# A change to a kernel

A Trainium2 kernel in raw Bass. Each change is traced through the code before it is run; then its result is given, and at the end why.

## The inputs

From the reference program:

~~~python
kernel_name = 'mk_seq_preln_d1_jaxref_r8_c0f7f3'
~~~

The reference program's inputs, by name, type and shape:

~~~text
L0_attn_x: float32 [4, 512, 128]
L0_attn_W_rvk: float32 [384, 128]
L0_attn_W_out: float32 [128, 128]
L0_attn_time_decay: float32 [128]
L0_attn_time_first: float32 [128]
L0_ffn_Wqkv: float32 [6, 128, 3072]
L0_ffn_q_scale: float32 [6, 64]
L0_ffn_k_scale: float32 [6, 64]
L0_ffn_Wo: float32 [6, 1024, 128]
L0_ffn_ln_g: float32 [6, 128]
L0_ffn_ln_b: float32 [6, 128]
L0_ffn_W1: float32 [6, 128, 682]
L0_ffn_b1: float32 [6, 682]
L0_ffn_W2: float32 [6, 341, 128]
L0_ffn_b2: float32 [6, 128]
~~~

## The kernel

This version passes the check below. Parts that the changes do not touch are left out, as marked.

~~~python
from contextlib import ExitStack
import numpy as np
import concourse.bass as bass
from concourse import mybir
F32 = mybir.dt.float32
F32R = mybir.dt.float32r
BF16 = mybir.dt.bfloat16
I32 = mybir.dt.int32
ALU = mybir.AluOpType
ACT = mybir.ActivationFunctionType
AX = mybir.AxisListType
P = 128
BATCH, SEQ = 4, 512
DEPTH, HEADS, DH, WINDOW = 6, 16, 64, 32
INNER = HEADS * DH
NBLK = SEQ // P
NWIN = P // WINDOW
ITEMS = DEPTH * BATCH
BLOCKS = ITEMS * NBLK
# ... lines 20 to 27 left out
NHID = len(HID)
# ... lines 29 to 32 left out
def shape_constants():
# ... lines 34 to 40 left out
    power = (t - SEQ // 2) / np.float32(WINDOW // 2)
# ... lines 42 to 50 left out
    q = np.arange(P)[:, None] % WINDOW
    j = np.arange(2 * WINDOW)[None, :]
    own = np.where((j >= q) & (j <= q + WINDOW), 0.0, MASKED)
    first = np.where(j < WINDOW, MASKED, own)
# ... lines 55 to 60 left out
def need(eng, sem, value, most=None):
    value = value if most is None else min(value, most)
    if value > 0:
        eng.wait_ge(sem, value)
# ... lines 65 to 115 left out
def build(nc, x, w_rvk, w_out, time_decay, time_first, w_qkv, q_scale, k_scale, w_o, ln_g, ln_b,
          w_1, b_1, w_2, b_2, ident_in, center_in, rot_in, mask_in, out):
    x_res_dram = nc.dram_tensor("x_res_scratch", (P, BATCH, SEQ), F32, kind="Internal").ap()
    with ExitStack() as whole:
# ... lines 120 to 123 left out
        bank = [whole.enter_context(nc.psum_tensor(f"bank{i}", [P, 512], F32)) for i in range(6)]
        wide = whole.enter_context(nc.psum_tensor("wide", [P, 2, 512], F32))
# ... lines 126 to 143 left out
def time_mixing(nc, weights, w_qkv, bank, x, w_rvk, w_out, time_decay, time_first, q_scale, k_scale,
# ... lines 145 to 148 left out
    with ExitStack() as ctx:
# ... lines 150 to 268 left out
        def _(dve):
# ... lines 270 to 343 left out
            def residual(b):
                if not finished_here(b):
                    return
                p = b % 2
                dve.wait_ge(o_ready, b + 1)
                dve.wait_ge(xt_evac, 2 * b + 2)
                need(dve, stored[p], 16 * (b // 2))
                need(dve, cen_ready, b - 1)
                dve.tensor_tensor(x_res[:, p], bank[5][:], x_t[:, b], ALU.add).then_inc(res_ready, 1)
# ... lines 353 to 384 left out
            for b in range(BATCH):
                scan_state(b)
                residual(b - 1)
# ... lines 388 to 479 left out
        def _(pe):
            def turn_x(b):
# ... lines 482 to 485 left out
                for j in range(NBLK):
                    mm = pe.transpose(bank[0][:, j * P:(j + 1) * P], xn[:, b * NBLK + j, :], ident[:])
                mm.then_inc(xt_ready, 1)
                pe.wait_ge(loaded_x[b], 16)
                need(pe, xt_evac, 2 * b)
                for j in range(NBLK):
                    mm = pe.transpose(bank[1][:, j * P:(j + 1) * P], x_nat[:, b * NBLK + j, :], ident[:])
                mm.then_inc(xt_ready, 1)
# ... lines 494 to 503 left out
            def centre(b):
# ... lines 505 to 512 left out
                for j in range(NBLK):
                    mm = pe.matmul(bank[7][:, j:j + 1], xsq[:, p, j * P:(j + 1) * P], mean_col[:], start=True, stop=True)
                mm.then_inc(st_ready, 1)
# ... lines 516 to 521 left out
            def widen(b):
# ... lines 523 to 525 left out
                for j in range(NBLK):
                    mm = pe.transpose(bank[7][:, j * P:(j + 1) * P],
                                      rstd2[:, b % 2, j:j + 1].to_broadcast([P, P]), ident[:])
                mm.then_inc(bc_ready, 1)
            pe.wait_ge(loaded_w, 32)
            for j in range(3):
                mm = pe.transpose(bank[7][:, j * P:(j + 1) * P], w_rvk_nat[:, j, :], ident[:])
            mm.then_inc(w_t_ready, 1)
# ... lines 534 to 550 left out
def transformer(nc, bank, wide, weights, w_qkv, q_scale, k_scale, w_o, w_1, w_2, ident, center, mean_col, x_state, vecs, qk_rows,
# ... lines 552 to 556 left out
    STEPS = BLOCKS + TAIL_STEPS
    PAD = WINDOW
    NORMS = QK_CHUNKS * HPC
    N_CONST = 9
    HELD = ITEMS - 2
    SINES = 3
    FIRST_SPLIT = 3 * NBLK
    with ExitStack() as ctx:
# ... lines 565 to 600 left out
        projected, qk_turned, scored, p_turned = sems("projected", 6), sems("qk_turned", 4), sem("scored"), sems("p_turned", 2)
# ... lines 602 to 609 left out
        v_taken, squared, qk_taken = sems("v_taken", 2), sems("squared", 4), sems("qk_taken", 4)
        exp_done, p_taken, o_taken = sems("exp_done", 2), sems("p_taken", 2), sems("o_taken", 2)
        xs_copied, xs2_ready, cen_taken = sem("xs_copied"), sem("xs2_ready"), sem("cen_taken")
        xn_ready, gelu_done = sem("xn_ready"), sem("gelu_done")
        added, normed, xs_ready = sems("added", 4), sems("normed", 4), sem("xs_ready")
        raw_used, tables_ready = weights.raw_used, weights.tables_ready
        def live(g):
            return 0 <= g < BLOCKS
        def real(item):
            return 0 <= item < ITEMS
        def layer_of(item):
            return item // BATCH
        def last(item):
            return ITEMS - BATCH <= item < ITEMS
        def batch_slot(item):
            return x_state[:, item % BATCH, :]
        def gate_bank(m, j):
            if m == HELD:
                return bank[1]
            return bank[(6, 1, 3)[j]] if m == ITEMS - 1 else bank[5]
        def up_bank(m, j):
            if m == HELD:
                return bank[0]
            return bank[(4, 0, 2)[j]] if m == ITEMS - 1 else bank[4]
        def gated_of(m, j):
            if m == HELD and j > 0:
                return probs[:, 0, j - 1, :]
# ... lines 637 to 642 stand in the diff
            return g + 1 if live(g) else BLOCKS + 1
        def bank_of(c):
            return bank[c % 2]
        block = ctx.enter_context(nc.Block())
        @block.sync
        def _(sp):
            def move_v(g):
                if not live(g):
                    return
                item, t = divmod(g, NBLK)
                sp.wait_ge(v_taken[0], g + 1)
                sp.wait_ge(v_taken[1], g + 1)
                sp.dma_start(v[PAD:P, t, 0, :, :], v[0:P - PAD, t, 1, :, :]).then_inc(v_moved[t], 16)
                if t > 0:
                    sp.dma_start(v[0:PAD, t, 0, :, :], v[P - PAD:P, t - 1, 1, :, :]).then_inc(v_moved[t], 16)
            def load_w_o(layer):
                need(sp, wo_done, BATCH * NBLK * (layer - 1))
                sp.dma_start(w_o_s[:, layer % 2, :, :], w_o[layer].rearrange("(p r) n -> r p n", r=P)).then_inc(w_o_loaded, 16)
            def load_w_1(layer):
                sp.wait_ge(raw_used, W_CHUNKS * (layer + 1))
                sp.dma_start(weights.raw[:].rearrange("p a c -> p (a c)")[:, 0:2 * DIM_INNER], w_1[layer]).then_inc(w_1_loaded, 16)
            def load_w_2(layer):
                need(sp, y_ready, BATCH * layer)
                sp.dma_start(w_2_s[:, 0:2, :], w_2[layer, 0:2 * P].rearrange("(j r) n -> r j n", r=P)).then_inc(w_2_loaded, 16)
                sp.dma_start(w_2_s[0:HID[2], 2, :], w_2[layer, 2 * P:]).then_inc(w_2_loaded, 16)
# ... lines 668 to 684 left out
            def behind_scores(step):
                need(sp, scored, 2 * (step - 1), 2 * BLOCKS)
# ... lines 687 to 723 left out
        def _(pool):
# ... lines 725 to 736 left out
            def normalise(g, c):
                if not live(g):
                    return
                pool.wait_ge(rooted, g + 1)
                pool.wait_ge(added[c], g + 1)
                view = qk[:, g % 2, c, :].rearrange("p (h d) -> p h d", d=DH)
                pool.tensor_tensor(view, view, rnorm[:, g % 2, c * HPC:(c + 1) * HPC].unsqueeze(2)
                                   .to_broadcast([P, HPC, DH]), ALU.mult).then_inc(normed[c], 1)
# ... lines 745 to 758 left out
            for step in range(STEPS):
# ... lines 760 to 783 left out
                normalise(step - 1, 3)
# ... lines 785 to 787 left out
                normalise(step - 1, 0)
# ... lines 789 to 795 left out
                normalise(step - 1, 2)
# ... lines 797 to 805 left out
                normalise(step - 1, 1)
# ... lines 807 to 817 left out
        def _(dve):
# ... lines 819 to 881 left out
            def maximum(g, r):
                if not live(g):
                    return
                dve.wait_ge(scored, 2 * (g + 1))
                dve.tensor_reduce(row_max[:, r, :], bank[4 + r][:].rearrange("p (s k) -> p s k", k=2 * WINDOW),
                                  AX.X, ALU.max).then_inc(maxed[r], 1)
            def shift(g, r):
                if not live(g):
                    return
                dve.wait_ge(maxed[r], g + 1)
                need(dve, p_turned[r], g - 1)
                dve.tensor_tensor(probs[:, g % 2, r, :].rearrange("p (s k) -> p s k", k=2 * WINDOW),
                                  bank[4 + r][:].rearrange("p (s k) -> p s k", k=2 * WINDOW),
                                  row_max[:, r, :].unsqueeze(2).to_broadcast([P, HPC, 2 * WINDOW]),
                                  ALU.subtract).then_inc(shifted[r], 1)
            def normalise(g, m):
                if not live(g):
                    return
                sums = wide[:, :, 0:4 * (DH + 1)].rearrange("p w (s d) -> p w s d", d=DH + 1)
                dve.wait_ge(weighed[m], 2 * (g + 1))
                dve.reciprocal(row_sum[:, m, :, :].unsqueeze(3), sums[:, :, :, DH:DH + 1]).then_inc(inverted[m], 1)
                dve.wait_ge(inverted[m], g + 1)
                need(dve, o_turned[m], g)
                dve.tensor_tensor(o[:, m, :, :, :], sums[:, :, :, 0:DH],
                                  row_sum[:, m, :, :].unsqueeze(3).to_broadcast([P, 2, 4, DH]),
                                  ALU.mult).then_inc(o_normed[m], 1)
            def residual(g):
                if not live(g):
                    return
                item, t = divmod(g, NBLK)
                cols = slice(P * t, P * (t + 1))
                dve.wait_ge(wo_done, g + 1)
                dve.tensor_tensor(x1[:, item % 2, cols], bank[4][:, 0:P], batch_slot(item)[:, cols],
                                  ALU.add).then_inc(x1_done, 1)
# ... lines 916 to 933 left out
                dve.wait_ge(rstd_wide, m + 1)
                dve.wait_ge(cen_taken, 2 * (m + 1))
                need(dve, up_ready, NHID * m)
                dve.scalar_tensor_tensor(xn[:], xc[:], vecs[:, LN_G, layer_of(m):layer_of(m) + 1], bank[4][:],
                                         ALU.mult, ALU.mult).then_inc(xn_scaled, 1)
            def gate(m, j):
                if not real(m):
                    return
                n = HID[j]
                dve.wait_ge(gelu_done, NHID * m + j + 1)
                dve.wait_ge(up_ready, NHID * m + j + 1)
                need(dve, y_ready, m)
                dve.scalar_tensor_tensor(hidden[0:n, j, :], up_bank(m, j)[0:n, :],
                                         vecs[0:n, B1_UP + j, layer_of(m):layer_of(m) + 1],
                                         gated_of(m, j)[0:n, :], ALU.add, ALU.mult).then_inc(hidden_ready, 1)
            def finish_item(m):
                if not real(m):
                    return
                dve.wait_ge(y_ready, m + 1)
                dve.wait_ge(x1_done, NBLK * (m + 1))
                if last(m):
                    dve.wait_ge(x1_full, m % BATCH + 1)
                dve.scalar_tensor_tensor(batch_slot(m), bank[5][:], vecs[:, B2, layer_of(m):layer_of(m) + 1],
                                         x1[:, m % 2, :], ALU.add, ALU.add).then_inc(x2_done, 1)
# ... lines 958 to 963 stand in the diff
                rotate(step, 0)
                if step == BLOCKS + 4:
                    gate(HELD, 2)
                if t == 0:
                    scale_xn(item - 2)
                if step == BLOCKS + 4:
                    finish_item(HELD)
# ... lines 971 to 978 stand in the diff
                if step == 1:
                    late_state()
                maximum(step - 2, 0)
                maximum(step - 2, 1)
                shift(step - 2, 0)
                sum_squares(step, 0)
                shift(step - 2, 1)
                rotate(step, 2)
                residual(step - 3)
                sum_squares(step, 1)
                rotate(step, 3)
                if t == 0 and not held:
                    gate(item - 2, 0)
                if step == BLOCKS + 3:
                    gate(HELD, 1)
                if t == 3:
                    take_var(item - 1)
                sum_squares(step, 2)
                if t == 1 and not held:
                    finish_item(item - 2)
                sum_squares(step, 3)
                if step == 0:
                    late_var()
                normalise(step - 2, 0)
        @block.scalar
        def _(act):
# ... lines 1005 to 1020 left out
            def take_v(g, n):
# ... lines 1022 to 1029 left out
                act.copy(v[:, t, 1, n * HPC:(n + 1) * HPC, 0:DH],
                         bank_of(c)[:].rearrange("p (h d) -> p h d", d=DH)).then_inc(v_taken[n], 1)
# ... lines 1032 to 1036 left out
                act.activation(squares[:, c % 2, :], bank_of(Q0 + c)[:], ACT.Square).then_inc(squared[c], 1)
            def take_qk(g, c):
                if not live(g):
                    return
                t = g % NBLK
                act.wait_ge(qk_turned[c], g + 1)
                need(act, scored, 2 * g)
                pairs = slice(4 * (c % 2), 4 * (c % 2) + 4)
                dst = q_t[:, pairs, :] if c < 2 else k_t[:, pairs, PAD + P * t:PAD + P * (t + 1)]
                act.copy(dst, bank[2 + c % 2][:].rearrange("p (h d) -> p h d", d=P)).then_inc(qk_taken[c], 1)
            def exponentiate(g, r):
                if not live(g):
                    return
                act.wait_ge(shifted[r], g + 1)
                act.activation(probs[:, g % 2, r, :], probs[:, g % 2, r, :], ACT.Exp, scale=QK_SCALE).then_inc(exp_done[r], 1)
            def take_probs(g, r):
                if not live(g):
                    return
                act.wait_ge(p_turned[r], g + 1)
                need(act, weighed[1], 2 * g)
                act.copy(p_t[:, r, :, :], bank[2 + r][:].rearrange("p (s q) -> p s q", q=P)).then_inc(p_taken[r], 1)
            def take_o(g, m):
                if not live(g):
                    return
                act.wait_ge(o_turned[m], g + 1)
# ... lines 1062 to 1068 stand in the diff
                act.wait_ge(x1_done, NBLK * (m + 1))
                need(act, centred, m)
                act.copy(xs2[0:half, :], x1[0:half, m % 2, :]).then_inc(xs2_ready, 1)
                act.copy(xs2[half:P, 1:SEQ], x1[half:P, m % 2, 0:SEQ - 1]).then_inc(xs2_ready, 1)
            def take_centred(m):
                if not real(m):
                    return
                act.wait_ge(centred, m + 1)
                need(act, hidden_ready, NHID * m if m < ITEMS - 1 else NHID * HELD + 1)
                if m < ITEMS - 1:
                    need(act, up_ready, NHID * m)
                else:
                    act.wait_ge(xn_ready, m)
                act.activation(xsq[:], bank[5][:], ACT.Square).then_inc(cen_taken, 1)
                act.copy(xc[:], bank[5][:]).then_inc(cen_taken, 1)
            def late_centred():
                act.wait_ge(late.cen_ready, BATCH)
                act.activation(late.xsq, bank[6][:], ACT.Square).then_inc(late.cen_evac, 1)
                act.copy(late.xc, bank[6][:]).then_inc(late.cen_evac, 1)
            def bias_xn(m):
                if not real(m):
                    return
                act.wait_ge(xn_scaled, m + 1)
                bias = vecs[:, LN_B, layer_of(m):layer_of(m) + 1]
                act.activation(xn_hi[:], xn[:], ACT.Identity, bias=bias).then_inc(xn_copied, 1)
                act.wait_ge(xn_copied, 2 * m + 1)
                act.activation(xn[:], xn[:], ACT.Identity, bias=bias).then_inc(xn_copied, 1)
            def gelu(m, j):
                if not real(m):
                    return
                n = HID[j]
                act.wait_ge(gate_ready, NHID * m + j + 1)
                if j == 0:
                    act.wait_ge(var_done, m + 1)
                need(act, hidden_ready, NHID * m + j - (m == ITEMS - 1 and j > 0))
                if m == HELD and j > 0:
                    act.wait_ge(p_turned[j - 1], BLOCKS)
                act.activation(gated_of(m, j)[0:n, :], gate_bank(m, j)[0:n, :], ACT.Gelu,
                               bias=vecs[0:n, B1_GATE + j, layer_of(m):layer_of(m) + 1]).then_inc(gelu_done, 1)
            def take_out(m):
                if not last(m):
                    return
                b = m % BATCH
                act.wait_ge(out_turned, b + 1)
                if b < BATCH - 1:
                    need(act, out_stored, 16 * b)
                else:
                    act.wait_ge(summed[2], BLOCKS)
                act.copy(o_nat_of(b).rearrange("p j c -> p (j c)"), out_bank(m)[:]).then_inc(out_taken, 1)
            act.wait_ge(constants_ready, N_CONST)
            shift_tokens(0, 0)
            shift_tokens(0, 1)
# ... lines 1121 to 1126 stand in the diff
                    shift_tokens(item + 1, 0)
                if t == 3:
                    shift_tail(item - 1)
                if step == BLOCKS + 3:
                    gelu(HELD, 1)
                take_v(step, 0)
                take_qk(step - 2, 0)
                if t == 1 and not held:
                    gelu(item - 2, 2)
                if step == BLOCKS + 5:
                    take_out(HELD)
                take_qk(step - 2, 1)
                if t == 0:
                    bias_xn(item - 2)
                if t == 3:
                    take_centred(item - 1)
                if step == BLOCKS + 3:
                    gelu(HELD, 2)
                square(step, 0)
                take_o(step - 3, 0)
                square(step, 1)
                if step == 0:
                    late_centred()
                take_o(step - 3, 1)
                exponentiate(step - 2, 0)
                take_qk(step - 1, 3)
                exponentiate(step - 2, 1)
                if t == 0 and item > 0:
                    shift_tokens(item, 1)
                square(step, 2)
                take_probs(step - 2, 0)
                take_probs(step - 2, 1)
                if t == 2 and not held:
# ... lines 1160 to 1167 stand in the diff
        @block.tensor
        def _(pe):
            def lean(step, t):
                return 3 * NBLK <= step < BLOCKS and step % NBLK == t
            def project(g, c):
                if not live(g):
                    return
                item, t = divmod(g, NBLK)
                if t == 0:
                    pe.wait_ge(raw_used, W_CHUNKS * layer_of(item) + c + 1)
                if t % 2 == 0 and c == 0:
                    pe.wait_ge(xs_ready, 2 * item + t // 2 + 1)
                    if g == 0:
                        pe.wait_ge(constants_ready, N_CONST)
                if c == V0:
                    need(pe, squared[3], g)
                if c == Q0:
                    need(pe, v_taken[1], g)
                if c == Q1:
                    pe.wait_ge(v_taken[0], g + 1)
                if c >= K0:
                    pe.wait_ge(squared[c - 2 - Q0], g + 1)
                l_hi, l_lo = xs_hi[:, P * t:P * (t + 1)], xs_lo[:, P * t:P * (t + 1)]
                n = weights.slot(layer_of(item), c)
# ... lines 1192 to 1199 left out
            def late_variance():
                pe.wait_ge(late.cen_evac, 2 * BATCH - 1)
                for j in range(NBLK):
                    mm = pe.matmul(bank[7][:, j:j + 1], late.xsq[:, j * P:(j + 1) * P], mean_col[:], start=True, stop=True)
                mm.then_inc(late.st_ready, 1)
            def late_widen():
                pe.wait_ge(late.seeded, BATCH)
                pe.wait_ge(rooted, 1)
                for j in range(NBLK):
                    mm = pe.transpose(bank[7][:, j * P:(j + 1) * P],
                                      rnorm[:, 0, NORMS + j:NORMS + j + 1].to_broadcast([P, P]), ident[:])
                mm.then_inc(late.bc_ready, 1)
            def turn_qk(g, c, before, value):
                if not live(g):
                    return
                pe.wait_ge(normed[c], g + 1)
                if not (c == Q1 - Q0 and lean(g + 1, 2)):
                    need(pe, before, value)
                for j in range(4):
                    mm = pe.transpose(bank[2 + c % 2][:, j * P:(j + 1) * P],
                                      qk[:, g % 2, c, j * P:(j + 1) * P], ident[:])
                mm.then_inc(qk_turned[c], 1)
# ... lines 1222 to 1229 left out
            def score(g, step):
                if not live(g):
                    return
                item, t = divmod(step, NBLK)
                if not lean(step, 3):
                    for c in range(QK_CHUNKS):
                        pe.wait_ge(qk_taken[c], g + 1)
                    need(pe, x1_done, g - 1)
                    need(pe, shifted[0], g)
                    need(pe, shifted[1], g)
                if t == 0:
                    need(pe, xn_scaled, item - 1, ITEMS)
                if t == 1:
                    need(pe, hidden_ready, NHID * (item - 1), NHID * HELD)
                if t == 2:
                    need(pe, x2_done, item - 1, ITEMS)
                if t == 3:
                    need(pe, cen_taken, 2 * item, 2 * ITEMS)
                if t == 0:
                    need(pe, var_taken, item - 1, ITEMS)
                for h in range(4):
                    for r in range(2):
                        row = slice(DH * r, DH * (r + 1))
                        cuts = mask_cuts(step, 2 * h + r)
                        for part, cols in enumerate(map(slice, cuts, cuts[1:])):
                            pe.matmul(bank[4 + r][WINDOW * h:WINDOW * (h + 1), cols], ident_bf[row, DH * r:DH * r + WINDOW],
                                      mask_bf[row, min(g % NBLK, 1), cols], start=(part == 0), stop=True,
                                      skip_group_check=(part > 0))
                tok = P * (g % NBLK)
                for s in range(2):
                    for place in range(NWIN):
                        w = 2 * (place % 2) + place // 2
                        col = (NWIN * s + place) * 2 * WINDOW
                        for h in range(4):
                            pair = 4 * s + h
                            for r in range(2):
                                row = slice(DH * r, DH * (r + 1))
                                mm = pe.matmul(bank[4 + r][WINDOW * h:WINDOW * (h + 1), col:col + 2 * WINDOW],
                                               q_t[row, pair, WINDOW * w:WINDOW * (w + 1)],
                                               k_t[row, pair, tok + WINDOW * w:tok + WINDOW * w + 2 * WINDOW],
                                               start=False, stop=True, skip_group_check=True)
                                if s == 1 and place == NWIN - 1 and h == 3:
                                    mm.then_inc(scored, 1)
            def turn_probs(g, r):
                if not live(g):
                    return
                pe.wait_ge(exp_done[r], g + 1)
                if r == 0:
                    if not lean(g + 2, 2):
                        need(pe, o_taken[0], g)
# ... lines 1280 to 1286 stand in the diff
            def weigh(g, m):
                if not live(g):
                    return
                item, t = divmod(g, NBLK)
                if m == 0:
                    pe.wait_ge(p_taken[1], g + 1)
                    pe.wait_ge(v_moved[t], (16 if t == 0 else 32) * (item + 1))
                    if not lean(g + 2, 2):
                        pe.wait_ge(p_taken[0], g + 1)
                        need(pe, o_normed[1], g)
                    if g == 0:
                        pe.wait_ge(late.xl_ready, BATCH)
                else:
                    pe.wait_ge(o_normed[0], g + 1)
                for s in range(2):
                    for r in range(2):
                        quad = 2 * s + r
                        for h in range(4):
                            for w in range(2):
                                row = slice(2 * WINDOW * w, 2 * WINDOW * (w + 1))
                                mm = pe.matmul(wide[WINDOW * h:WINDOW * (h + 1), w, quad * (DH + 1):(quad + 1) * (DH + 1)],
                                               p_t[row, r, 2 * s + m, WINDOW * h:WINDOW * (h + 1)],
                                               v[row, t, m, 8 * s + 2 * h + r, :], start=True, stop=True)
                                if quad == 3 and h == 3:
                                    mm.then_inc(weighed[m], 1)
            def turn_o(g, m):
                if not live(g):
                    return
                if m == 1 or not lean(g + 3, 3):
                    pe.wait_ge(o_normed[m], g + 1)
                if m == 0 or not lean(g + 3, 2):
# ... lines 1318 to 1326 stand in the diff
                if not live(g):
                    return
                layer = layer_of(g // NBLK)
                if not lean(g + 3, 2):
                    pe.wait_ge(w_o_loaded, 16 * (layer + 1))
                    pe.wait_ge(o_taken[0], g + 1)
                    pe.wait_ge(o_taken[1], g + 1)
                    need(pe, x1_done, g)
                need(pe, shifted[0], g + 2, BLOCKS)
                for p in range(PAIRS):
                    mm = pe.matmul(bank[4][:, 0:P], w_o_s[:, layer % 2, p, :], o_t[:, g % 2, p, :],
                                   start=(p == 0), stop=(p == PAIRS - 1))
                mm.then_inc(wo_done, 1)
            def centre(m):
                if not real(m):
                    return
                pe.wait_ge(xs2_ready, 2 * (m + 1))
                if not lean(NBLK * (m + 1) + 3, 3):
                    need(pe, shifted[1], NBLK * (m + 1) + 1, BLOCKS)
                    need(pe, x2_done, m, HELD)
                need(pe, out_taken, m - (ITEMS - BATCH), BATCH - 2)
                pe.matmul(bank[5][:], center[:], xs2[:], start=True, stop=True).then_inc(centred, 1)
            def variance(m):
                if not real(m):
                    return
                pe.wait_ge(cen_taken, 2 * (m + 1))
                need(pe, x1_done, NBLK * (m + 1) + 1, BLOCKS)
                for j in range(NBLK):
                    mm = pe.matmul(bank[4][:, j:j + 1], xsq[:, j * P:(j + 1) * P], mean_col[:], start=True, stop=True)
                mm.then_inc(var_done, 1)
            def widen_rstd(m):
# ... lines 1358 to 1361 left out
                for j in range(NBLK):
                    mm = pe.transpose(bank[4][:, j * P:(j + 1) * P],
                                      rnorm[:, g % 2, NORMS + j:NORMS + j + 1].to_broadcast([P, P]), ident[:])
                mm.then_inc(rstd_wide, 1)
            def expand(m, j):
                if not real(m):
                    return
                if j == 0:
                    pe.wait_ge(w_1_split, 4 * (layer_of(m) + 1))
                    pe.wait_ge(xn_copied, 2 * m + 1)
                    if m == HELD:
                        pe.wait_ge(v_taken[1], BLOCKS)
                        pe.wait_ge(squared[3], BLOCKS)
                    elif m == ITEMS - 1:
                        pe.wait_ge(o_normed[1], BLOCKS)
                        pe.wait_ge(x1_done, BLOCKS)
                    else:
                        need(pe, shifted[1], NBLK * (m + 2) - 1, BLOCKS)
                        need(pe, x1_done, NBLK * (m + 2) - 2, BLOCKS)
                elif m < ITEMS - 1:
                    pe.wait_ge(hidden_ready, NHID * m + j)
                elif j == 1:
                    pe.wait_ge(hidden_ready, NHID * m)
                else:
                    pe.wait_ge(o_taken[0], BLOCKS)
                    pe.wait_ge(o_taken[1], BLOCKS)
                sides = ((gate_bank(m, j), NHID + j, gate_ready), (up_bank(m, j), j, up_ready))
                def from_hi(dst, tile):
                    pe.matmul(dst[:], w_1_hi[:, tile, :], xn_hi[:], start=True, stop=False)
                    pe.matmul(dst[:], w_1_lo[:, tile, :], xn_hi[:], start=False, stop=False)
                def from_lo(dst, tile, signal):
                    pe.matmul(dst[:], w_1_hi[:, tile, :], xn_lo[:], start=False, stop=True).then_inc(signal, 1)
                if j == 0:
                    for dst, tile, signal in sides:
                        from_hi(dst, tile)
                    pe.wait_ge(xn_ready, m + 1)
                    for dst, tile, signal in sides:
                        from_lo(dst, tile, signal)
                else:
                    for dst, tile, signal in sides:
                        from_hi(dst, tile)
                        from_lo(dst, tile, signal)
            def contract(m):
                if not real(m):
                    return
                pe.wait_ge(w_2_loaded, 32 * (layer_of(m) + 1))
                if m < ITEMS - 1:
                    pe.wait_ge(hidden_ready, NHID * (m + 1))
                if m >= HELD:
                    pe.wait_ge(cen_taken, 2 * ITEMS)
                    need(pe, x2_done, m, HELD + 1)
                need(pe, shifted[1], NBLK * (m + 2), BLOCKS)
                for j in range(NHID):
                    n = HID[j]
                    if m == ITEMS - 1:
                        pe.wait_ge(hidden_ready, NHID * m + j + 1)
                    mm = pe.matmul(bank[5][:], w_2_s[0:n, j, :], hidden[0:n, j, :], start=(j == 0), stop=(j == NHID - 1))
                mm.then_inc(y_ready, 1)
            def keep_busy(n):
                for _ in range(n):
                    pe.matmul(wide[:, 1, :], ident_bf[:], mask_bf[:, 1, :], start=True, stop=True)
            def turn_out(m):
                if not last(m):
                    return
                pe.wait_ge(x2_done, m + 1)
                need(pe, shifted[1], NBLK * (m + 2) + 1, BLOCKS)
                for j in range(NBLK):
                    mm = pe.transpose(out_bank(m)[:, j * P:(j + 1) * P], batch_slot(m)[:, j * P:(j + 1) * P], ident[:])
                mm.then_inc(out_turned, 1)
# ... lines 1431 to 1436 stand in the diff
                if t == 1 and not held:
                    expand(item - 2, 2)
                if t == 3:
                    centre(item - 1)
                if step == 0:
                    late_output()
                weigh(step - 3, 1)
                if step == BLOCKS + 4:
                    expand(HELD, 2)
                if t == 0:
                    widen_rstd(item - 2)
                if step == BLOCKS + 4:
# ... lines 1449 to 1456 stand in the diff
                project(step, K1)
                if step == 0:
                    late_variance()
                if step == 1:
# ... lines 1461 to 1468 stand in the diff
                    contract(item - 2)
                turn_probs(step - 2, 0)
                turn_probs(step - 2, 1)
                if t == 0 and not held:
                    expand(item - 2, 0)
                if t == 2 and not held:
                    turn_out(item - 2)
                if step == BLOCKS + 3:
                    keep_busy(4)
                if t == 3:
                    variance(item - 1)
                project(step, V1)
# ... lines 1481 to 1488 stand in the diff
        "L0_ffn_Wqkv", "L0_ffn_q_scale", "L0_ffn_k_scale", "L0_ffn_Wo", "L0_ffn_ln_g", "L0_ffn_ln_b",
        "L0_ffn_W1", "L0_ffn_b1", "L0_ffn_W2", "L0_ffn_b2"]
def kernel(**inputs):
    import numpy as _np
    import concourse.bacc as _bacc
    from concourse import mybir as _mybir
    from concourse.bass_utils import run_bass_kernel_spmd as _run
    nc = _bacc.Bacc("TRN2", target_bir_lowering=False, num_devices=1)
    arrays, args = {}, []
    for name in _INS:
        arrays[f"in_{name}"] = _np.ascontiguousarray(inputs[name])
    for name, a in shape_constants().items():
        arrays[f"const_{name}"] = a
    for name, a in arrays.items():
        args.append(nc.dram_tensor(name, a.shape, _mybir.dt.from_np(a.dtype), kind="ExternalInput").ap())
    args.append(nc.dram_tensor("out_0", (BATCH, SEQ, P), F32, kind="ExternalOutput").ap())
    build(nc, *args)
    r = _run(nc, [arrays], core_ids=[0])
    return r.results[0]["out_0"]
~~~

## The check

Each version is built for the chip and then run in the instruction-level simulator with its race detector on. The run must end, and the outputs must be finite and agree with the reference within bounds. A version can fail by a data race, a semaphore race, a deadlock, NaN or inf, wrong values, a read of memory that it has not written, or a refusal by the build. The simulator fills memory that was never written with NaN and refuses most reads of bytes that still belong to an earlier tile.

## Change 1, to the kernel above

~~~diff
--- before.py
+++ after.py
@@ -637,6 +637,8 @@
             return xs2 if m == ITEMS - 1 and j == 1 else gated
         def out_bank(m):
             return bank[7] if m == HELD else bank[5]
+        def o_bank(g, m):
+            return bank[1] if g == BLOCKS - 2 and m == 1 else bank[2 + m]
         def o_nat_of(b):
             return squares[:, 0, :].rearrange("p (j c) -> p j c", c=P) if b == BATCH - 1 else o_nat
         def root_count(g):
@@ -958,6 +960,20 @@
             for step in range(STEPS):
                 item, t = divmod(step, NBLK)
                 held = item - 2 == HELD
+                if step == BLOCKS + 1:
+                    maximum(BLOCKS - 1, 0)
+                    maximum(BLOCKS - 1, 1)
+                    shift(BLOCKS - 1, 0)
+                    shift(BLOCKS - 1, 1)
+                    normalise(BLOCKS - 2, 1)
+                    normalise(BLOCKS - 1, 0)
+                    residual(BLOCKS - 2)
+                    continue
+                if step == BLOCKS + 2:
+                    normalise(BLOCKS - 1, 1)
+                    gate(HELD, 0)
+                    residual(BLOCKS - 1)
+                    continue
                 if t == 1 and not held:
                     gate(item - 2, 1)
                 root(step - 1)
@@ -971,8 +987,6 @@
                 if t == 1 and not held:
                     gate(item - 2, 2)
                 normalise(step - 3, 1)
-                if step == BLOCKS + 2:
-                    gate(HELD, 0)
                 rotate(step, 1)
                 if step == 0:
                     late_residual()
@@ -1062,7 +1076,7 @@
                 need(act, wo_done, g - 1)
                 dst = o_t[:, g % 2, :, :].rearrange("p a (w m q) -> p w m a q", w=2, q=WINDOW)
                 act.copy(dst[:, :, m, :, :],
-                         bank[2 + m][:].rearrange("p (w a q) -> p w a q", w=2, q=WINDOW)).then_inc(o_taken[m], 1)
+                         o_bank(g, m)[:].rearrange("p (w a q) -> p w a q", w=2, q=WINDOW)).then_inc(o_taken[m], 1)
             def shift_tail(m):
                 if not real(m):
                     return
@@ -1121,6 +1135,21 @@
             for step in range(STEPS):
                 item, t = divmod(step, NBLK)
                 held = item - 2 == HELD
+                if step == BLOCKS + 1:
+                    take_qk(BLOCKS - 1, 0)
+                    take_qk(BLOCKS - 1, 1)
+                    take_o(BLOCKS - 2, 0)
+                    exponentiate(BLOCKS - 1, 0)
+                    exponentiate(BLOCKS - 1, 1)
+                    take_probs(BLOCKS - 1, 0)
+                    take_probs(BLOCKS - 1, 1)
+                    take_o(BLOCKS - 2, 1)
+                    continue
+                if step == BLOCKS + 2:
+                    take_o(BLOCKS - 1, 0)
+                    take_o(BLOCKS - 1, 1)
+                    gelu(HELD, 0)
+                    continue
                 if t == 1 and not held:
                     gelu(item - 2, 1)
                 if t == 2:
@@ -1160,8 +1189,6 @@
                     take_out(item - 2)
                 if t == 0 and not held:
                     gelu(item - 2, 0)
-                if step == BLOCKS + 1:
-                    gelu(HELD, 0)
                 square(step, 3)
                 take_qk(step - 1, 2)
                 take_v(step, 1)
@@ -1280,7 +1307,7 @@
                 else:
                     need(pe, qk_taken[3], g + 2, BLOCKS)
                     if g + 2 > BLOCKS:
-                        need(pe, o_taken[1], g)
+                        pe.wait_ge(qk_taken[1], BLOCKS)
                 for j in range(4):
                     mm = pe.transpose(bank[2 + r][:, j * P:(j + 1) * P], probs[:, g % 2, r, j * P:(j + 1) * P], ident[:])
                 mm.then_inc(p_turned[r], 1)
@@ -1318,9 +1345,11 @@
                     need(pe, qk_taken[m], g + 2, BLOCKS)
                 if g + 2 > BLOCKS:
                     pe.wait_ge(p_taken[m], g + 1)
+                if g == BLOCKS - 2 and m == 1:
+                    pe.wait_ge(v_taken[1], BLOCKS)
                 for w in range(2):
                     for s in range(2):
-                        mm = pe.transpose(bank[2 + m][:, (2 * w + s) * P:(2 * w + s + 1) * P],
+                        mm = pe.transpose(o_bank(g, m)[:, (2 * w + s) * P:(2 * w + s + 1) * P],
                                           o[:, m, w, 2 * s:2 * s + 2, :].rearrange("p r d -> p (r d)"), ident[:])
                 mm.then_inc(o_turned[m], 1)
             def merge_heads(g):
@@ -1431,6 +1460,25 @@
             for step in range(STEPS):
                 item, t = divmod(step, NBLK)
                 held = item - 2 == HELD
+                if step == BLOCKS + 1:
+                    turn_qk(BLOCKS - 1, 0, qk_taken[2], BLOCKS)
+                    turn_o(BLOCKS - 2, 0)
+                    score(BLOCKS - 1, step)
+                    weigh(BLOCKS - 2, 1)
+                    turn_probs(BLOCKS - 1, 0)
+                    turn_probs(BLOCKS - 1, 1)
+                    turn_o(BLOCKS - 2, 1)
+                    weigh(BLOCKS - 1, 0)
+                    merge_heads(BLOCKS - 2)
+                    continue
+                if step == BLOCKS + 2:
+                    weigh(BLOCKS - 1, 1)
+                    turn_o(BLOCKS - 1, 0)
+                    expand(HELD, 0)
+                    turn_o(BLOCKS - 1, 1)
+                    merge_heads(BLOCKS - 1)
+                    expand(HELD, 1)
+                    continue
                 turn_qk(step - 2, 0, qk_taken[2], step - 1)
                 project(step, V0)
                 project(step, Q0)
@@ -1449,8 +1497,8 @@
                     contract(HELD)
                 project(step, Q1)
                 turn_o(step - 3, 0)
+                turn_o(step - 3, 1)
                 score(step - 2, step)
-                turn_o(step - 3, 1)
                 project(step, K0)
                 if step == 0:
                     late_centre()
@@ -1461,8 +1509,6 @@
                     late_widen()
                 turn_qk(step - 1, 3, o_taken[1], step - 2)
                 merge_heads(step - 3)
-                if step == BLOCKS + 2:
-                    expand(HELD, 1)
                 if step == BLOCKS + 5:
                     turn_out(HELD)
                 if t == 1 and not held:
@@ -1481,8 +1527,6 @@
                 turn_qk(step - 1, 2, p_taken[0], step - 1)
                 weigh(step - 2, 0)
                 turn_qk(step - 1, 1, p_taken[1], step - 1)
-                if step == BLOCKS + 1:
-                    expand(HELD, 0)
                 if t == 0 and not held:
                     expand(item - 2, 1)
 _INS = ["L0_attn_x", "L0_attn_W_rvk", "L0_attn_W_out", "L0_attn_time_decay", "L0_attn_time_first",
~~~

### Trace

1. The diff, hunk by hunk (BLOCKS = 96, ITEMS = 24, HELD = 22, NBLK = 4).
 - `o_bank(g, m)`: bank[1] for g = 94, m = 1, otherwise bank[2 + m].
 - DVE loop: steps 97 and 98 get their own bodies ending in `continue`; the old `gate(HELD, 0)` at step 98 goes.
 - ACT `take_o`: reads `o_bank(g, m)`.
 - ACT loop: own bodies for steps 97 and 98; the old `gelu(HELD, 0)` at 97 goes.
 - PE `turn_probs`, r = 1 tail: the wait on o_taken[1] becomes `pe.wait_ge(qk_taken[1], BLOCKS)`.
 - PE `turn_o`: writes `o_bank`; adds a v_taken[1] wait for g = 94, m = 1.
 - PE loop: own bodies for 97 and 98; old expand(HELD, 0) and (HELD, 1) go.
 - PE loop, every ordinary step: `turn_o(step - 3, 1)` moves from behind `score(step - 2, step)` to before it. It touches bank[3], o_turned[1], and the waits on o_normed[1] and qk_taken[1].

2. Tail, PE step 97. `turn_qk(95, 0)` writes bank[2]. `turn_o(94, 0)` waits qk_taken[0] >= 96, so bank[2] has been read. `score(95, 97)` is not lean, so it waits all four qk_taken >= 96. `turn_probs(95, 1)` then writes bank[3]; its dropped o_taken[1] wait matters only if turn_o(94, 1) had used bank[3], and `o_bank(94, 1)` is bank[1]. The substitution is consistent.

3. Does bank[1] stay safe for block 94? turn_o(94, 1) waits `v_taken[1]` >= 96, the last ACT read of projected V1, though the squares also use these alternating banks. `square(step, 3)` stands before `take_v(step, 1)` on the ACT queue, which is strict FIFO. Next writer: expand(22, 0), whose gate side is bank[1]. Before it, merge_heads(94) is not lean (step 97 >= 96) and waits o_taken[1] >= 95, so take_o(94, 1) has finished. That closes this reuse.

4. Can the tail deadlock? In step 97, score(95) feeds maximum and shift, then exponentiate; weigh(94, 1) feeds normalise(94, 1), which stands after the shifts; turn_probs(95) needs exp_done, which follows take_o(94, 0), and that needs turn_o(94, 0), issued earlier. weigh(95, 0) needs p_taken and o_normed[1] >= 95, both reachable. take_o(94, 1) comes after turn_o(94, 1), and merge_heads(94) is last. In step 98, expand(22, 0) precedes gelu(22, 0), gate(22, 0), then expand(22, 1) waiting hidden_ready >= 67. No cycle in the printed waits.

5. Now the move in ordinary steps. Does turn_o(step-3, 1) before score deadlock? It waits o_normed[1] >= step - 2, from DVE `normalise(step - 3, 1)`, which stands before `maximum(step - 2, 0)`, the first consumer of score. weigh(step-3, 1) stands earlier on PE. No cycle there.

6. Which waits did the old position supply? In `turn_o`:
 `if m == 0 or not lean(g + 3, 2):` / `need(pe, qk_taken[m], g + 2, BLOCKS)`.
 With g = step - 3, m = 1 and lean(step, 2), that is steps 14, 18, ..., 94, the qk_taken[1] wait is skipped. The old order let it be skipped because score(step-2, step) at t = 2 is not lean(step, 3) and executes `pe.wait_ge(qk_taken[c], g + 1)` for all c, including qk_taken[1] >= step - 1, which equals (step - 3) + 2. That wait now comes after the write.

7. Step 14 by hand. At the end of step 13, PE runs `turn_qk(12, 1, ...)`: transposes into bank[2 + 1 % 2] = bank[3]. In step 14 ACT runs take_v(14, 0), take_qk(12, 0), take_qk(12, 1); the last one reads bank[3] and raises qk_taken[1] to 13. PE in step 14 now runs turn_o(11, 0), turn_o(11, 1), score(12, 14). turn_o(11, 1) has lean(14, 2) true (12 <= 14 < 96, 14 % 4 = 2), so it waits only o_normed[1] >= 12; `g + 2 > BLOCKS` is false and the new v_taken line is for g = 94. It writes all of bank[3].

8. Does any earlier PE wait in step 14 cover take_qk(12, 1)?
 - turn_qk(12, 0): normed[0] >= 13 and qk_taken[2] >= 13; take_qk(12, 2) was issued by ACT in step 13, earlier.
 - project V0: squared[3] >= 14, from step 13, and xs_ready >= 8, from step 12. Q0: v_taken[1] >= 14, from step 13.
 - weigh(11, 1): o_normed[0] >= 12, from DVE normalise(11, 0) in step 13.
 - project Q1: v_taken[0] >= 15, from take_v(14, 0), which ACT runs ahead of take_qk.
 - turn_o(11, 0): qk_taken[0] >= 13, from take_qk(12, 0), exactly one ACT instruction before the one in question.
 None reaches qk_taken[1] = 13. Project K0's squared[0] >= 15, which would cover it, stands after turn_o(11, 1).

9. Could o_normed[1] >= 12 carry it through DVE? normalise(11, 1) waits weighed[1] >= 24, inverted[1] and o_turned[1] >= 11; these come from weigh(11, 1), already listed, from DVE, and from turn_o(10, 1) in step 13. Before it in DVE step 14 stand root(13) and rotate(14, 0); their bodies are left out. The printed data flow gives rotate no need of qk_taken[1]: it uses the Q0 projection and the qk slot, which turn_qk on PE frees. An edge through square(14, 0) would be the only natural candidate, and its guard lines are left out too. Nothing printed supplies the order.

10. The consequence: PE may overwrite bank[3] while ACT reads it. By the Trainium skill's PSUM page, a TensorE write and a ScalarE read on one bank and quadrant at once are a collision, and the hardware does not arbitrate. Actual timing may let take_qk finish first, so values might be right, but order is missing for a detector that follows semaphores.

11. Are other lean steps harmed? At t = 3, 0 and 1, m = 1 keeps its qk_taken[1] wait. Score at lean t = 3 leans on cen_taken >= 2 * item, raised by take_centred, after take_qk on ACT; the move does not remove that.

12. Weighing: the tail bodies appear consistent. The moved turn_o loses the wait that its lean skip relied on, at 21 steps beginning with 14, well before the tail. The forecast is an unordered PE write against an ACT read of bank[3]; the remaining doubt is an unseen wait in rotate or root.

Verdict before the run: it fails with a data race (chance of passing: 9 in 100).

### Result

The version failed with a data race.

~~~text
PsumBankConflict: PSUM bank conflict (core 0): PE WRITE(bank3) and the earlier Activation READ(bank3) both use PSUM bank 3, partitions 0-31, and nothing orders them: the earlier instruction is Activation instruction #318 and engine PE is only synchronized with Activation instructions through #317.
Prior Instruction I-11935 : ACT TensorCopy wait:S[scored]>=24 out=[dt.float32@q_t_set+512:[[1024, 128], [1, 512]]] in=[dt.float32@bank3_set:[[512, 128], [1, 512]]]  update:S[qk_taken1]++1
Current Instruction I-19694 :  PE Matmult wait:S[o_normed1]>=12 out=[dt.float32@bank3_set:[[512, 128], [1, 128]]] in=[dt.float32@ident_set:[[128, 128], [1, 128]], dt.float32@o_set+512:[[1024, 128], [1, 128]]] start_tensor_calc=True stop_tensor_calc=True is_transpose=True tile_size=(128, 128) tile_position=(0, 0) 
~~~

## Trying a fix

Steps 6 to 8 found this: #318 is take_qk(12, 1), and PE, synchronized through #317, writes bank3 in turn_o(11, 1). The repair must supply qk_taken[1] >= 13 before that write. Dropping turn_o's lean exception does so at every affected step and keeps the move.

~~~diff
--- before.py
+++ after.py
@@ -1342,6 +1342,5 @@
                 if m == 1 or not lean(g + 3, 3):
                     pe.wait_ge(o_normed[m], g + 1)
-                if m == 0 or not lean(g + 3, 2):
-                    need(pe, qk_taken[m], g + 2, BLOCKS)
+                need(pe, qk_taken[m], g + 2, BLOCKS)
                 if g + 2 > BLOCKS:
                     pe.wait_ge(p_taken[m], g + 1)
~~~

The unconditional wait orders every ordinary turn_o(g, 1) write after the ACT read of bank[3]. At lean t = 2 steps, score formerly waited for the same count at this PE position, so the wait should add no cycle. In the tail, the printed waits cover banks 0 to 4 and the o_taken counts. The remaining risk is a fault there, in steps 97 and 98, which the early stop at step 14 hid, or one resting on left-out lines. Chance of passing: 88 in 100.

The patched version passed the check.

The pass confirms that the unconditional `need` supplies the missing order and that steps 97 and 98, hidden by the early stop, run clean under the simulator; the patched version was not run on a chip. The patch cures the fault. At lean t = 2 steps `score` asks for the same count next on PE, so the patch keeps the move and gives up only the skip.

## Why change 1 failed

A wait that orders one engine after another, and whose order is still needed, may be skipped only while an earlier wait on the same queue already gives it, directly or through another engine. Before the change, `score(step - 2, step)` did so: at t = 2 it is not lean, and it ran `pe.wait_ge(qk_taken[c], g + 1)` for every chunk ahead of `turn_o(step - 3, 1)`.

The Trainium skill's PSUM page gives the rule that a TensorE write and a ScalarE read of one bank and quadrant must be kept apart. By that page a chip is exposed too: an overlap raises `PSUM_COLLISION`, and the colliding read mostly returns wrong data. A write that lands first replaces the scores' operands.

The trace in hindsight. Steps 6 to 8 decided it and hold: the lean skip, the `score` wait that had covered it, and the search through the earlier PE waits. Lean steps 14 to 94 in fours are 21, as step 12 counts. Step 9 rested on the left-out bodies of `root` and `rotate`; the failed run settles that they supply no order. Steps 3 and 4 fit the second run, since the patched version keeps that tail and passed.

To carry over. When an instruction group moves earlier on its queue, list each wait it skips under a condition and find which neighbour supplied it; a neighbour that now comes later no longer covers the write.
